# A change to a kernel

A Trainium2 kernel in Tile for eight cores. Each change is traced through the code before it is run; then its result is given, and at the end why.

## The inputs

From the reference program:

~~~python
kernel_name = 'mk_adj_resnorm_d1_adj_r2_81babd'
_drawn_inputs = setup_float32
def setup_float32(seed: int=0):
    np.random.seed(seed)
    _w = jnp.asarray
    def _rec_inputs():
        import jax
        import jax.numpy as jnp
        _gk = jax.random.key(0)
        x = -0.000929 + 1 * jax.random.normal(jax.random.fold_in(_gk, 1), (2048, 256), jnp.float32)
        _w = (1.0 + jnp.arange(2048, dtype=jnp.float32)) ** (-0.5)
        _w = _w / _w.mean()
        _pij = jnp.clip(0.0078125 * _w[:, None] * _w[None, :], 0.0, 1.0)
        _a = jax.random.uniform(jax.random.fold_in(_gk, 2), (2048, 2048)) < _pij
        _af = _a.astype(jnp.float32)
        _af = _af * jax.random.uniform(jax.random.fold_in(_gk, 3), (2048, 2048), jnp.float32, 0.05, 5.22011)
        adj = _af
        return (x, adj)
    x, adj = _rec_inputs()
    def _L0_gnn_setup():
        import jax, jax.numpy as jnp
        import numpy as np
        N = 1024
        HID = 256
        H = 8
        key = jax.random.key(0)
        ks = jax.random.split(key, 8)
        x = jax.random.normal(ks[0], (N, HID), dtype=jnp.float32)
        sp = jax.random.normal(ks[1], (N, N), dtype=jnp.float32)
        zero_mask = jax.random.uniform(ks[2], (N, N)) < 0.2
        spatial_encoding = jnp.where(zero_mask, 0.0, sp)
        edge_encoding = jax.random.normal(ks[3], (N, N), dtype=jnp.float32)
        s = 1.0 / np.sqrt(HID)
        Wq = jax.random.normal(ks[4], (HID, HID * H), dtype=jnp.float32) * s
        Wk = jax.random.normal(ks[5], (HID, HID * H), dtype=jnp.float32) * s
        Wv = jax.random.normal(ks[6], (HID, HID * H), dtype=jnp.float32) * s
        Wout = jax.random.normal(ks[7], (HID * H, HID), dtype=jnp.float32) * (1.0 / np.sqrt(HID * H))
        return {'x': x, 'spatial_encoding': spatial_encoding, 'edge_encoding': edge_encoding, 'Wq': Wq, 'Wk': Wk, 'Wv': Wv, 'Wout': Wout}
    _L0_gnn_all = _L0_gnn_setup()
    _L0_gnn_in = {k: v for k, v in _L0_gnn_all.items() if k in ('Wq', 'Wk', 'Wv', 'Wout')}
    del _L0_gnn_all
    return {'x': x, 'adj': adj, 'L0_gnn_Wq': _L0_gnn_in['Wq'], 'L0_gnn_Wk': _L0_gnn_in['Wk'], 'L0_gnn_Wv': _L0_gnn_in['Wv'], 'L0_gnn_Wout': _L0_gnn_in['Wout']}
def setup_float32(seed=0):
    import zlib
    import numpy as np
    out = dict(_drawn_inputs(seed))
    spreads = {}
    factors = {}
    for name, (base, spread) in spreads.items():
        noise = np.random.default_rng([zlib.crc32(name.encode()), seed]).standard_normal(out[name].shape)
        drawn = base * np.exp(spread * noise) if base else spread * noise
        out[name] = jnp.asarray(drawn.astype(out[name].dtype))
    for name, factor in factors.items():
        out[name] = (out[name] * factor).astype(out[name].dtype)
    return out
def setup_inputs():
    return {k: jnp.asarray(v).astype(jnp.bfloat16) for k, v in setup_float32(0).items()}
~~~

## The kernel

This version passes the check below.

~~~python
from contextlib import ExitStack
from concourse import bass, mybir, masks
AF = mybir.ActivationFunctionType
ALU = mybir.AluOpType
AX = mybir.AxisListType
BF = mybir.dt.bfloat16
F32 = mybir.dt.float32
N, D, H = 2048, 256, 8
GROUPS = [list(range(8))]
TINY = 1e-36
CUT = 96
PARTS = [[(0, 256)], [(CUT, 256), (0, CUT)]]
EPS = 1e-5
LIM_N = 800.0
LIM_A = 10.0
PIECES = [(0, 3), (3, 1)]
def input_shard_spec():
    ax = ("core_a", "core_b", "hbm")
    return {
        "x": (ax, None),
        "L0_gnn_Wout": (ax, None),
    }
def kernel(tc, ins, outs):
    nc = tc.nc
    x, adj = ins["x"], ins["adj"]
    wq, wk, wv, wo = (ins["L0_gnn_" + n] for n in ("Wq", "Wk", "Wv", "Wout"))
    out = outs[0]
    with ExitStack() as es:
        cst = es.enter_context(tc.sbuf_pool(name="cst", bufs=1))
        ppool = es.enter_context(tc.sbuf_pool(name="pp", bufs=2))
        small = es.enter_context(tc.sbuf_pool(name="small", bufs=2))
        ps_a = es.enter_context(tc.psum_pool(name="ps_a", bufs=4))
        ps_y = es.enter_context(tc.psum_pool(name="ps_y", bufs=4))
        x_sb = cst.tile([128, 2, D], BF, name="x_sb")
        W = {n: cst.tile([128, 2, N], BF, name=f"w{n}", tag=f"w{n}") for n in "qkv"}
        adj_sb = cst.tile([128, 8, 512], BF, name="adj_sb", tag="adj")
        wo_sb = cst.tile([128, 2, D], BF, name="wo_sb")
        xres = cst.tile([64, 4, D], BF, name="xres")
        xc = cst.tile([64, 4, D], F32, name="xc")
        xown = cst.tile([128, 4, D], BF, name="xown")
        eown = cst.tile([128, 4, 16, 64], BF, name="eown", tag="eown")
        eall = [cst.tile([128, 8, 16, 64], BF, name=f"eall{j}") for j in range(4)]
        yrecv = [cst.tile([64, 8, D], BF, name=f"yrecv{j}") for j in range(3)]
        spare = eall[0][:].rearrange("p r m n -> p (r m n)").rearrange("p (k r d) -> p k r d", k=4, r=8)
        oall = [spare[0:64, j] for j in range(3)]
        yrecv3 = [[cst.tile([128, n, c1 - c0], BF, name=f"yrecv3{i}{c0}") for c0, c1 in PARTS[i]]
                  for i, (_, n) in enumerate(PIECES)]
        oall3 = [spare[16 * b0:16 * (b0 + n), 3] for b0, n in PIECES]
        frecv = cst.tile([1, 8, 1], F32, name="frecv")
        es.enter_context(tc.manual_schedule())
        ident = cst.tile([128, 128], BF, name="ident")[:]
        nc.gpsimd.memset(ident, 0.0)
        nc.gpsimd.affine_select(
            out=ident, in_=ident, compare_op=ALU.not_equal, fill=1.0, base=0,
            pattern=[[-1, 128]], channel_multiplier=1)
        nc.scalar.preload_act_table_set("natural_log_exp_and_others")
        warm = cst.tile([128, 512], BF, name="warm")
        nc.vector.memset(warm[:], 0.0)
        def load_w(nm, w, lo, hi):
            nc.sync.dma_start(out=W[nm][:, :, lo:hi], in_=w[:, lo:hi].rearrange("(t p) d -> p t d", p=128))
        nc.sync.dma_start(out=x_sb[:], in_=x[:, :].rearrange("(t p) d -> p t d", p=128))
        load_w("q", wq, 0, 256)
        load_w("q", wq, 256, 512)
        load_w("q", wq, 512, 1024)
        load_w("q", wq, 1024, 2048)
        load_w("k", wk, 0, 1024)
        def load_adj(t):
            src = adj[bass.ds(pid * 256 + 128 * t, 128), :].rearrange("(f b) (q y) -> q b f y", b=32, q=4)
            for q in range(4):
                nc.sync.dma_start(out=adj_sb[32 * q:32 * q + 32, 4 * t:4 * t + 4, :], in_=src[q])
        load_w("k", wk, 1024, 2048)
        pid = nc.sync.partition_id()
        load_w("v", wv, 0, 1024)
        load_adj(0)
        nc.sync.dma_start(out=wo_sb[:], in_=wo[:, :].rearrange("(t p) d -> p t d", p=128))
        load_adj(1)
        load_w("v", wv, 1024, 2048)
        for s in range(8):
            nc.sync.dma_start(out=xown[16 * s:16 * s + 16], in_=x[192:256, :].rearrange("(b a) d -> a b d", a=16))
        def open_block(shared, sems):
            return es.enter_context(ExitStack()), tc.collective(
                replica_groups=GROUPS, shared_outs=[t[:] for t in shared], sems=sems)
        blk, c1 = open_block(eall, 3)
        cc = blk.enter_context(c1)
        esem = cc.sems
        wps = ps_a.tile([128, 512], F32, name="a")
        for i in range(4):
            nc.tensor.matmul(wps[:], lhsT=warm[:, 0:128], rhs=warm[:], start=True, stop=True)
        selw = cst.tile([128, 176], BF, name="selw")
        nc.vector.memset(selw[:], 0.0)
        with nc.allow_low_precision(reason="sums of one 1 and zeros"):
            nc.vector.tensor_reduce(out=selw[:, 32:48], in_=ident.rearrange("p (r a) -> p a r", a=16),
                                    op=ALU.add, axis=AX.X)
        epst = cst.tile([128, 1], F32, name="epst")
        nc.gpsimd.memset(epst[:], EPS)
        ones = cst.tile([128, 1], BF, name="ones")
        nc.gpsimd.memset(ones[:], 1.0)
        own16 = cst.tile([128, 16], BF, name="own16")
        nc.gpsimd.tensor_copy(own16[:], ident[:, bass.ds(nc.gpsimd.partition_id() * 16, 16)])
        mown = cst.tile([128, 4], F32, name="mown")
        own = cst.tile([128, 1], F32, name="own")
        xTk = cst.tile([128, 2, 256], BF, name="xTk")
        xTp = cst.tile([128, 2, 256], BF, name="xTp")
        pts = [ps_a.tile([128, 128], BF, name="a"), ps_a.tile([128, 128], BF, name="a"),
               ps_y.tile([128, 256], BF, name="y")]
        for t in range(2):
            nc.tensor.transpose(pts[t][:], x_sb[:, t, 0:128], ident)
        for t in range(2):
            nc.tensor.transpose(pts[2][:, t * 128:(t + 1) * 128], x_sb[:, t, 128:256], ident)
        def order_q(kb, t, src, cp):
            s0, s1 = (4 * t, 4 * t + 4) if t is not None else (0, 8)
            cp(xTp[:, kb, :].rearrange("p (g s a) -> p g s a", g=16, s=8)[:, :, s0:s1],
               src[:].rearrange("p (s g a) -> p g s a", s=s1 - s0, g=16))
        def order_k(kb, t, src, cp):
            q0, q1 = (2 * t, 2 * t + 2) if t is not None else (0, 4)
            cp(xTk[:, kb, :].rearrange("p (m q a) -> p q m a", m=16, q=4)[:, q0:q1],
               src[:].rearrange("p (q m a) -> p q m a", q=q1 - q0, m=16))
        order_q(0, 0, pts[0], nc.vector.tensor_copy)
        order_q(0, 1, pts[1], nc.vector.tensor_copy)
        order_q(1, None, pts[2], nc.scalar.copy)
        order_k(0, 0, pts[0], nc.vector.tensor_copy)
        order_k(0, 1, pts[1], nc.vector.tensor_copy)
        order_k(1, None, pts[2], nc.scalar.copy)
        qT = cst.tile([128, 2, N], BF, name="qT")
        kT = cst.tile([128, 2, N], BF, name="kT")
        def bank(i):
            return ps_a if i % 2 else ps_y
        def proj(nm, c, xt):
            i = c + (nm == "q")
            ps = bank(i).tile([128, 2, 256], F32, name="a", tag="a" if i % 2 else "y")
            for db in range(2):
                for kb in range(2):
                    nc.tensor.matmul(
                        ps[:, db, :],
                        lhsT=W[nm][:, kb, c * 256 + db * 128:c * 256 + db * 128 + 128],
                        rhs=xt[:, kb, :], start=kb == 0, stop=kb == 1)
            return ps
        def evac(i, o, a):
            if i % 2:
                nc.scalar.copy(o, a)
            else:
                nc.vector.tensor_copy(o, a)
        def spread(t, c):
            return t[:].rearrange("p t (i c) -> p t i c", c=8)[:, :, :, c]
        ets, nzs = {}, {}
        def e_exp(j):
            ets[j] = small.tile([128, 2, 512], BF, name="et")
            nc.scalar.activation(ets[j][:], adj_sb[:, 2 * j:2 * j + 2, :], AF.Exp, scale=2.0)
        def e_mask(j):
            nz = cst.tile([128, 2, 512], BF, name="nz", tag="nz")
            nc.vector.tensor_scalar(nz[:], adj_sb[:, 2 * j:2 * j + 2, :], 0.0, None, op0=ALU.not_equal)
            eng = nc.gpsimd if j else nc.vector
            eng.tensor_tensor(out=ets[j][:], in0=ets[j][:], in1=nz[:], op=ALU.mult)
        def e_turn(j):
            nc.vector.transpose(
                out=eown[:, j].rearrange("p m (f b) -> p f m b", f=2),
                in_=ets[j][:].rearrange("p f (m a) -> p f m a", a=32))
        def e_send(j):
            cc.remote_dma_broadcast_einops(
                eall[j][:].rearrange("p r m n -> p r (m n)"),
                eown[:, j].rearrange("p m n -> p (m n)"),
                remote_sem=esem[min(j, 2)], repeat="R p f -> S p R f")
            if j < 2:
                cc.wait_inc(esem[j], 16, acquire=[eall[j][:]])
            elif j == 3:
                cc.wait_inc(esem[2], 32, acquire=[eall[2][:], eall[3][:]])
        def half_rows(t, ap):
            return ap.rearrange("p (g s a) -> p g s a", g=16, s=8)[:, :, 4 * t:4 * t + 4]
        q0 = {(db, t): bank(db).tile([128, 128], F32, name="q0", tag="a" if db else "y")
              for t in range(2) for db in range(2)}
        for kb in range(2):
            for t in range(2):
                for db in range(2):
                    nc.tensor.matmul(q0[db, t][:], lhsT=W["q"][:, kb, db * 128:db * 128 + 128],
                                     rhs=half_rows(t, xTp[:, kb, :]), start=kb == 0, stop=kb == 1)
        for t in range(2):
            for db in range(2):
                evac(db, half_rows(t, spread(qT, 0)[:, db]),
                     q0[db, t][:].rearrange("p (g s a) -> p g s a", g=16, s=4))
        for c in range(1, 8):
            ps = proj("q", c, xTp)
            evac(c, spread(qT, c), ps[:])
        for c in range(8):
            ps = proj("k", c, xTk)
            evac(c, spread(kT, c), ps[:])
        e_exp(0)
        P = {}
        ysend = {}
        rc_end = cst.tile([128, 4], F32, name="rc_end")
        yp = {}
        def s_mm(j, mb):
            if mb == 0:
                P[j] = ppool.tile([128, 16, 512], BF, name="P")
            ps = ps_a.tile([128, 512], F32, name="a")
            for db in range(2):
                nc.tensor.matmul(ps[:], lhsT=kT[:, db, mb * 128:(mb + 1) * 128],
                                 rhs=qT[:, db, j * 512:(j + 1) * 512], start=db == 0, stop=db == 1)
            nc.scalar.activation(P[j][:, mb, :], ps[:], AF.Exp, scale=1.0 / 16)
        def mask(j, mb):
            pv = P[j][:, mb, :].rearrange("p (b s a) -> p b s a", b=4, s=8)
            ev = eall[j][:, :, mb, :].rearrange("p r (b a) -> p b r a", b=4)
            nc.vector.tensor_tensor(out=pv, in0=pv, in1=ev, op=ALU.mult)
        def av(j, b, m4):
            if m4 == 0:
                yp[j, b] = ps_y.tile([128, 512], F32, name="y")
                if b == 0:
                    ysend[j] = small.tile([128, 4, D], BF, name="ysend")
            for mb in range(4 * m4, 4 * m4 + 4):
                nc.tensor.matmul(yp[j, b][:, 0:D + 1], lhsT=P[j][:, mb, b * 128:(b + 1) * 128],
                                 rhs=vp[:, mb, :], start=mb == 0, stop=mb == 15)
            if m4 == 3:
                y = yp[j, b]
                rc = small.tile([128, 1], F32, name="rc")
                nc.vector.tensor_scalar_max(rc[:], y[:, D:D + 1], TINY)
                nc.vector.reciprocal(rc[:], rc[:])
                if (j, b) == (3, 0):
                    tts[2] = add_b(add_a(yrecv[2], nc.vector, BF), xc[:, 2], nc.vector)
                if j < 3:
                    nc.vector.tensor_scalar_mul(ysend[j][:, b, :], y[:, 0:D], rc[:])
                else:
                    nc.vector.scalar_tensor_tensor(out=ysend[3][:, b, :], in0=y[:, 0:D], scalar=rc[:],
                                                   in1=xadd[:, b], op0=ALU.mult, op1=ALU.add)
        def av_end(b, m8):
            hi = m8 < 2
            c0, c1 = (CUT, D + 1) if hi else (0, CUT)
            if m8 % 2 == 0:
                yp[b, hi] = ps_y.tile([128, 512], F32, name="y")
            y, rc = yp[b, hi], rc_end[:, b:b + 1]
            for mb in range(8 * (m8 % 2), 8 * (m8 % 2) + 8):
                nc.tensor.matmul(y[:, c0:c1], lhsT=P[3][:, mb, 128 * b:128 * b + 128], rhs=vp[:, mb, c0:c1],
                                 start=mb == 0, stop=mb == 15)
            if m8 == 1:
                nc.vector.tensor_scalar_max(rc, y[:, D:D + 1], TINY)
                nc.vector.reciprocal(rc, rc)
            if m8 % 2:
                c1 = min(c1, D)
                nc.vector.scalar_tensor_tensor(out=ysend[3][:, b, c0:c1], in0=y[:, c0:c1], scalar=rc,
                                               in1=xadd[:, b, c0:c1], op0=ALU.mult, op1=ALU.add)
        def ln(t1, rows, o, late=False):
            sqj = small.tile([64, D], BF, name="sqj")
            ss = small.tile([64, 1], F32, name="ss")
            nc.scalar.activation(sqj[0:rows], t1, AF.Square, accum_out=ss[0:rows])
            if late:
                nc.scalar.activation(ss[0:rows], ss[0:rows], AF.Abs_reciprocal_sqrt, bias=epst[0:rows], scale=1.0 / D)
            else:
                nc.scalar.activation(ss[0:rows], ss[0:rows], AF.Ln, bias=epst[0:rows], scale=1.0 / D)
                nc.scalar.activation(ss[0:rows], ss[0:rows], AF.Exp, scale=-0.5)
            nc.scalar.activation(o, t1, AF.Identity, scale=ss[0:rows])
        def centre(t, to, rows, n):
            mu = small.tile([128, 4], F32, name="mu")
            nc.vector.tensor_reduce(out=mu[0:rows, 0:n], in_=t, op=ALU.add, axis=AX.X)
            nc.vector.tensor_scalar_mul(mu[0:rows, 0:n], mu[0:rows, 0:n], -1.0 / D)
            for i in range(n):
                nc.vector.tensor_scalar(to[:, i], t[:, i], mu[0:rows, i:i + 1], None, op0=ALU.add)
        def ln_out(t1, rows, oa, sem, late=False):
            o = small.tile([64, D], BF, name="o")
            ln(t1, rows, o[0:rows], late)
            cc.remote_dma_broadcast_einops(oa, o[0:rows], remote_sem=sem, repeat="R p f -> S p R f")
        def store(oa, dst, parts=1):
            for r in range(0, 8, 8 // parts):
                nc.sync.dma_start(out=dst[:, r:r + 8 // parts], in_=oa[:, r:r + 8 // parts])
        def send(j):
            cc.remote_dma_broadcast_einops(
                yrecv[j][:], ysend[j][:], remote_sem=ysem[j],
                rearrange="R (S a) b c -> S (b a) R c")
            cc.wait_inc(ysem[j], 16, acquire=[yrecv[j][:]])
        tts = {}
        def add_a(yr, eng, dt=F32):
            tt = cst.tile([64, 7, D], F32, name="tt", tag="adj")
            t4 = cst.tile([64, 4, D], dt, name="t4", tag="t4")
            eng.tensor_tensor(out=t4[:], in0=yr[:, 0:4], in1=yr[:, 4:8], op=ALU.add)
            eng.tensor_tensor(out=tt[:, 4:6], in0=t4[:, 0:2], in1=t4[:, 2:4], op=ALU.add)
            return tt
        def add_b(tt, xr, eng):
            eng.tensor_tensor(out=tt[:, 6], in0=tt[:, 4], in1=xr, op=ALU.add)
            eng.tensor_tensor(out=tt[:, 6], in0=tt[:, 6], in1=tt[:, 5], op=ALU.add)
            return tt[:, 6]
        def out_rows(j):
            return out[:, :].rearrange("(r j p) d -> j p r d", r=8, j=4)[j]
        def fin_ln(j):
            ln_out(tts[j], 64, oall[j], osem[0])
            if j == 1:
                cc.wait_inc(osem[0], 32, acquire=[oall[0], oall[1]])
                store(oall[0], out_rows(0), parts=2)
                store(oall[1], out_rows(1))
        def send3(i, part=0):
            b0, n = PIECES[i]
            c0, c1 = PARTS[i][part]
            yr = yrecv3[i][part]
            sem = ysem[3 + i + part]
            cc.remote_dma_broadcast_einops(
                yr[:], ysend[3][:, b0:b0 + n, c0:c1], remote_sem=sem,
                rearrange="R (S a) b c -> S (R a) b c")
            if i:
                cc.wait_inc(sem, 16, acquire=[yr[:]])
            else:
                cc.wait_inc(sem, 32, acquire=[yr[:], oall[2]])
                store(oall[2], out_rows(2))
        r3 = {}
        HD = D // 2
        def red3(i, k, part=0):
            b0, n = PIECES[i]
            c0, c1 = PARTS[i][part]
            if (i, k) not in r3:
                r3[i, k] = ps_y.tile([128, HD], F32, name="y") if k else ps_a.tile([128, D], F32, name="a")
            lo = max(c0, HD * k)
            dst = r3[i, k][:, lo - HD * k:c1 - HD * k]
            for b in range(n):
                nc.tensor.matmul(dst, lhsT=selw[:, 32 - 16 * b:160 - 16 * b],
                                 rhs=yrecv3[i][part][:, b, lo - c0:c1 - c0], start=b == 0, stop=b == n - 1)
        rs3 = {}
        def fin3_a(i):
            rows = 16 * PIECES[i][1]
            sqj = small.tile([64, D], BF, name="sqj")
            ss = rs3[i] = small.tile([64, 1], F32, name="rs3")
            nc.scalar.activation(sqj[0:rows], r3[i, 0][0:rows], AF.Square, accum_out=ss[0:rows])
            nc.scalar.activation(ss[0:rows], ss[0:rows], AF.Abs_reciprocal_sqrt, bias=epst[0:rows], scale=1.0 / D)
        def fin3_b(i):
            b0, n = PIECES[i]
            rows = 16 * n
            o = small.tile([64, D], BF, name="o")
            nc.scalar.activation(o[0:rows, 0:HD], r3[i, 0][0:rows, 0:HD], AF.Identity, scale=rs3[i][0:rows])
            nc.vector.tensor_scalar_mul(o[0:rows, HD:D], r3[i, 1][0:rows], rs3[i][0:rows])
            cc.remote_dma_broadcast_einops(oall3[i], o[0:rows], remote_sem=osem[1 + i], repeat="R p f -> S p R f")
            cc.wait_inc(osem[1 + i], 16, acquire=[oall3[i]])
            store(oall3[i], out[:, :].rearrange("(r g) d -> g r d", r=8)[192 + 16 * b0:192 + 16 * (b0 + n)])
        vT = cst.tile([128, 2, N], BF, name="vT", tag="wq")
        vp = cst.tile([128, 16, D + 1], BF, name="vp", tag="wk")
        def v1(c):
            ps = proj("v", c, xTk)
            evac(c in (1, 3, 5), spread(vT, c), ps[:])
        def v2(c):
            ps = bank(c).tile([128, 2, 256], F32, name="a", tag="a" if c % 2 else "y")
            for hf in range(2):
                for db in range(2):
                    nc.tensor.matmul(ps[:, hf, :], lhsT=vT[:, db, (2 * c + hf) * 128:(2 * c + hf + 1) * 128],
                                     rhs=wo_sb[:, db, :], start=db == 0, stop=db == 1)
            evac(c, vp[:, 2 * c:2 * c + 2, 0:D], ps[:])
        stat = cst.tile([128, 1], F32, name="stat")
        flag = cst.tile([128, 33], BF, name="flag")
        sq = {}
        psn = {}
        sqa = cst.tile([128, 8, 512], BF, name="sqa", tag="sqa")
        sqf = sqa[:].rearrange("p f y -> p (f y)")
        def bound_adj():
            nc.gpsimd.tensor_tensor(out=sqa[:], in0=adj_sb[:], in1=adj_sb[:], op=ALU.mult)
        def bound_adj_mid(i):
            half = sqf[:, N * i:N * i + N]
            nc.vector.tensor_scalar(half, half, LIM_A * LIM_A, None, op0=ALU.is_gt)
            if i == 0:
                return
            w = N
            while w >= 256:
                nc.gpsimd.tensor_tensor(out=sqf[:, 0:w], in0=sqf[:, 0:w], in1=sqf[:, w:2 * w], op=ALU.add)
                w //= 2
        def bound_adj_end():
            nc.vector.tensor_reduce(out=stat[:], in_=sqf[:, 0:256], op=ALU.max, axis=AX.X)
            nc.vector.tensor_scalar(flag[:, 32:33], stat[:], 0.0, None, op0=ALU.is_gt)
        def sq_part(nm, i):
            if i == 0:
                sq[nm] = cst.tile([128, 2, N], BF, name="sq", tag="wv" if nm == "k" else "eown")
            src = qT[:] if nm == "q" else kT[:]
            cs = slice(512 * i, 512 * i + 512)
            t = sq[nm]
            nc.vector.tensor_tensor(out=t[:, :, cs], in0=src[:, :, cs], in1=src[:, :, cs], op=ALU.mult)
            nc.vector.tensor_tensor(out=t[:, 0, cs], in0=t[:, 0, cs], in1=t[:, 1, cs], op=ALU.add)
        def norms(lo, hi):
            if lo == 0:
                psn[0] = ps_a.tile([128, 32], F32, name="a")
            for i in range(lo, hi):
                nc.tensor.matmul(psn[0][:, i:i + 1], lhsT=sq["kq"[i // 16]][:, 0, 128 * (i % 16):128 * (i % 16) + 128],
                                 rhs=ones[:], start=True, stop=True)
        fsend = cst.tile([1, 1], F32, name="fsend")
        fint = cst.tile([1, 1], mybir.dt.int32, name="fint")
        fsum = cst.tile([1, 1], F32, name="fsum")
        def flag_own():
            nc.vector.tensor_scalar(flag[:, 0:32], psn[0][:], LIM_N, None, op0=ALU.is_gt)
        def flag_send():
            ps = ps_a.tile([128, 64], F32, name="a")
            nc.tensor.matmul(ps[0:1, 0:33], lhsT=ones[:], rhs=flag[:], start=True, stop=True)
            nc.vector.tensor_reduce(out=fsend[:], in_=ps[0:1, 0:33], op=ALU.max, axis=AX.X)
            cc.remote_dma_broadcast_einops(frecv[:], fsend[:], remote_sem=fsem, repeat="R p f -> S p R f")
            cc.wait_inc(fsem, 16, acquire=[frecv[:]])
        def flag_all():
            nc.vector.tensor_reduce(out=fsum[:], in_=frecv[:, :, 0], op=ALU.max, axis=AX.X)
            nc.vector.tensor_scalar_min(fint[:], fsum[:], 1.0)
        def flag_value():
            return nc.values_load(fint[0:1, 0:1], min_val=0, max_val=1)
        def exact():
            ysl = cst.tile([128, 16, D], BF, name="ysl", tag="wv")
            with tc.For_i(0, 16, 1) as g:
                L = ppool.tile([128, N], F32, name="L", tag="P")
                w = ppool.tile([128, 4, N], BF, name="w", tag="P")
                at, mk, pn = w[:, 0], w[:, 1], w[:, 2]
                pT = w[:, 3].rearrange("p (m n) -> p m n", m=16)
                for s in range(8):
                    nc.gpsimd.dma_start(out=w[16 * s:16 * s + 16, 2], in_=adj[bass.ds(g * 16 + 256 * s, 16), :])
                for k in range(4):
                    ps = ps_a.tile([128, 512], F32, name="a")
                    for db in range(2):
                        nc.tensor.matmul(ps[:], lhsT=qT[:, db, bass.ds(g * 128, 128)],
                                         rhs=kT[:, db, 512 * k:512 * k + 512],
                                         start=db == 0, stop=db == 1)
                    nc.scalar.activation(L[:, 512 * k:512 * k + 512], ps[:], AF.Copy, scale=1.0 / 16)
                for q in range(4):
                    nc.vector.tensor_copy(at.rearrange("p (m q a) -> p q m a", m=16, q=4)[:, q],
                                          pn.rearrange("p (q m a) -> p q m a", m=16, q=4)[:, q])
                nc.vector.scalar_tensor_tensor(out=L[:], in0=at, scalar=2.0, in1=L[:], op0=ALU.mult, op1=ALU.add)
                nc.vector.tensor_scalar(mk, at, 0.0, None, op0=ALU.not_equal)
                nc.vector.tensor_tensor(out=L[:], in0=L[:], in1=mk, op=ALU.mult)
                nc.vector.tensor_scalar(at, mk, 0.0, None, op0=ALU.is_equal)
                nc.vector.scalar_tensor_tensor(out=L[:], in0=at, scalar=-1e6, in1=L[:], op0=ALU.mult, op1=ALU.add)
                mx = small.tile([128, 1], F32, name="mx")
                nc.vector.tensor_reduce(out=mx[:], in_=L[:], op=ALU.max, axis=AX.X)
                nc.vector.tensor_scalar_mul(mx[:], mx[:], -1.0)
                sm = small.tile([128, 1], F32, name="sm")
                nc.scalar.activation(pn, L[:], AF.Exp, bias=mx[:], accum_out=sm[:])
                nc.vector.tensor_tensor(out=pn, in0=pn, in1=mk, op=ALU.mult)
                for k in range(2):
                    pt = ps_y.tile([128, 8, 128], BF, name="y")
                    for i in range(8):
                        m = (8 * k + i) * 128
                        nc.tensor.transpose(pt[:, i, :], pn[:, m:m + 128], ident)
                    nc.vector.tensor_copy(pT[:, 8 * k:8 * k + 8, :], pt[:])
                y = ps_y.tile([128, 512], F32, name="y")
                for mb in range(16):
                    nc.tensor.matmul(y[:, 0:D], lhsT=pT[:, mb, :], rhs=vp[:, mb, 0:D], start=mb == 0, stop=mb == 15)
                nc.vector.reciprocal(sm[:], sm[:])
                nc.vector.tensor_scalar_mul(ysl[:, bass.ds(g, 1), :].rearrange("p g d -> p (g d)"), y[:, 0:D], sm[:])
            quart = [eall[1 + k // 4][0:64, :, k % 4 * 4:k % 4 * 4 + 4, :].rearrange("p r m n -> p r (m n)")
                     for k in range(8)]
            land, gath = quart[0:4], quart[4:8]
            slow, c2 = open_block(eall[1:3], 2)
            cc = slow.enter_context(c2)
            slow_a, slow_b = cc.sems
            for j in range(4):
                cc.remote_dma_broadcast_einops(land[j], ysl[:, 4 * j:4 * j + 4, :], remote_sem=slow_a,
                                               rearrange="R (S a) b c -> S (b a) R c")
            cc.wait_inc(slow_a, 64, acquire=land)
            osl = cst.tile([64, 4, D], BF, name="osl")
            centre(xres[:, 3:4], xc[:, 3:4], 64, 1)
            for j in range(4):
                ln(add_b(add_a(land[j], nc.vector), xc[:, j], nc.vector), 64, osl[:, j])
            for j in range(4):
                cc.remote_dma_broadcast_einops(gath[j], osl[:, j], remote_sem=slow_b, repeat="R p f -> S p R f")
            cc.wait_inc(slow_b, 64, acquire=gath)
            for j in range(4):
                nc.gpsimd.dma_start(out=out[:, :].rearrange("(r j p) d -> j p r d", r=8, j=4)[j], in_=gath[j])
            slow.close()
        nc.vector.memset(vp[:, :, D:D + 1], 1.0)
        v1(0)
        e_mask(0)
        v1(1)
        for c in range(2, 8):
            for mb in {2: (0,), 3: (1,), 4: (2, 3), 5: (4,), 6: (), 7: (5,)}[c]:
                s_mm(0, mb)
            v1(c)
            if c == 2:
                e_turn(0)
                e_send(0)
            if c == 3:
                e_exp(1)
                e_mask(1)
            if c == 4:
                centre(wo_sb[:], wo_sb[:], 128, 2)
        s_mm(0, 6)
        s_mm(0, 7)
        e_turn(1)
        e_send(1)
        nc.gpsimd.dma_start(out=xres[:], in_=x[:, :].rearrange("(j p) d -> p j d", p=64))
        for c in range(8):
            v2(c)
            s_mm(0, 8 + c)
            if c == 1:
                e_exp(2)
                e_mask(2)
            if c == 4:
                e_turn(2)
                e_send(2)
                bound_adj()
            if c >= 1:
                mask(0, 2 * c - 2)
                mask(0, 2 * c - 1)
        mask(0, 14)
        mask(0, 15)
        for j in range(4):
            for st in range(16):
                if j < 3:
                    s_mm(j + 1, st)
                    if st >= 1:
                        mask(j + 1, st - 1)
                if j == 3 and st >= 8:
                    av_end(st // 4, st % 4)
                    if st == 13:
                        send3(1, 0)
                else:
                    av(j, st // 4, st % 4)
                if j == 0:
                    if st == 1:
                        e_exp(3)
                        e_mask(3)
                    if st == 5:
                        e_turn(3)
                        e_send(3)
                        blk.close()
                        blk, c1 = open_block(yrecv + oall[0:2], 4)
                        cc = blk.enter_context(c1)
                        ysem, osem = list(cc.sems[0:3]), [cc.sems[3]]
                    if st in (3, 6, 11, 13):
                        sq_part("k", {3: 0, 6: 1, 11: 2, 13: 3}[st])
                    if st in (8, 9):
                        bound_adj_mid(st - 8)
                if j == 1:
                    if st in (2, 5, 9, 12):
                        sq_part("q", {2: 0, 5: 1, 9: 2, 12: 3}[st])
                    if st == 1:
                        centre(xres[:, 0:3], xc[:, 0:3], 64, 3)
                    if st == 8:
                        bound_adj_end()
                        nc.vector.tensor_reduce(out=own[:], in_=own16[:], op=ALU.add, axis=AX.X)
                        xadd = cst.tile([128, 4, D], F32, name="xadd", tag="sqa")
                    if st in (9, 10, 11, 12):
                        nc.scalar.activation(xadd[:, st - 9], xown[:, st - 9], AF.Identity,
                                             accum_out=mown[:, st - 9:st - 8])
                if j == 2:
                    if st == 0:
                        nc.gpsimd.tensor_scalar(mown[:], mown[:], own[:], -1.0 / D, op0=ALU.mult, op1=ALU.mult)
                    if st in (1, 2, 3, 4):
                        nc.scalar.activation(xadd[:, st - 1], xown[:, st - 1], AF.Identity, scale=own[:],
                                             bias=mown[:, st - 1:st])
                if j == 3 and st == 0:
                    nc.scalar.preload_act_table_set("abs_reciprocal_sqrt_and_small")
                if j in (1, 2):
                    if st == 5:
                        tts[j - 1] = add_b(add_a(yrecv[j - 1], nc.gpsimd), xc[:, j - 1], nc.gpsimd)
                    if st == 12 - j:
                        fin_ln(j - 1)
                if j == 3:
                    if st == 11:
                        ln_out(tts[2], 64, oall[2], ysem[3], late=True)
                        send3(0)
            if j < 3:
                mask(j + 1, 15)
                send(j)
            if j == 2:
                blk.close()
                blk, c1 = open_block([yr for t in yrecv3 for yr in t] + oall[2:3] + oall3 + [frecv], 6)
                cc = blk.enter_context(c1)
                ysem += cc.sems[0:3]
                osem += cc.sems[3:5]
                fsem = cc.sems[5]
        send3(1, 1)
        red3(0, 0)
        fin3_a(0)
        red3(0, 1)
        fin3_b(0)
        norms(0, 16)
        red3(1, 0, 0)
        red3(1, 0, 1)
        fin3_a(1)
        red3(1, 1, 0)
        norms(16, 32)
        flag_own()
        fin3_b(1)
        flag_send()
        flag_all()
        blk.close()
        bad = flag_value()
        with tc.If(bad > 0, preferred_fallthrough_block=False):
            exact()
~~~

## The check

Each version is built for the chip and then run in the instruction-level simulator with its race detector on. The run must end, and the outputs must be finite and agree with the reference within bounds. A version can fail by a data race, a semaphore race, a deadlock, NaN or inf, wrong values, a read of memory that it has not written, or a refusal by the build. The simulator fills memory that was never written with NaN and refuses most reads of bytes that still belong to an earlier tile. Tile gives a tile its slot at its first write; tiles of one tag take their slots in the order in which the code first writes them, while other ready work may be reordered; a deadlock over slots is found when the kernel is built.

## Change 1, to the kernel above

~~~diff
--- before.py
+++ after.py
@@ -101,30 +101,35 @@
         own = cst.tile([128, 1], F32, name="own")
         xTk = cst.tile([128, 2, 256], BF, name="xTk")
         xTp = cst.tile([128, 2, 256], BF, name="xTp")
-        pts = [ps_a.tile([128, 128], BF, name="a"), ps_a.tile([128, 128], BF, name="a"),
-               ps_y.tile([128, 256], BF, name="y")]
+        def bank(i):
+            return ps_a if i % 2 else ps_y
+        SPAN = ((0, 64), (64, 128), (128, 256))
+        pts = {(kb, t): bank(1 - kb).tile([128, 128], BF, name="xt", tag="y" if kb else "a")
+               for t in range(2) for kb in range(2)}
+        def turned(kb, p0, p1):
+            t = p0 // 128
+            return pts[kb, t][:, p0 - 128 * t:p1 - 128 * t]
+        for p0, p1 in SPAN:
+            for kb in range(2):
+                rows = slice(p0 % 128, p0 % 128 + p1 - p0)
+                nc.tensor.transpose(turned(kb, p0, p1), x_sb[rows, p0 // 128, kb * 128:kb * 128 + 128],
+                                    ident[rows, rows])
+        def part_q(ap, p0, p1):
+            return ap.rearrange("p (g s a) -> p g s a", g=16, s=8)[:, :, p0 // 32:p1 // 32]
+        def order_q(kb, p0, p1, cp):
+            cp(part_q(xTp[:, kb, :], p0, p1),
+               turned(kb, p0, p1).rearrange("p (s g a) -> p g s a", s=(p1 - p0) // 32, g=16))
+        def order_k(kb, p0, p1, cp):
+            cp(xTk[:, kb, :].rearrange("p (m q a) -> p q m a", m=16, q=4)[:, p0 // 64:p1 // 64],
+               turned(kb, p0, p1).rearrange("p (q m a) -> p q m a", q=(p1 - p0) // 64, m=16))
+        for p0, p1 in SPAN:
+            order_q(0, p0, p1, nc.vector.tensor_copy)
+            order_q(1, p0, p1, nc.scalar.copy)
         for t in range(2):
-            nc.tensor.transpose(pts[t][:], x_sb[:, t, 0:128], ident)
-        for t in range(2):
-            nc.tensor.transpose(pts[2][:, t * 128:(t + 1) * 128], x_sb[:, t, 128:256], ident)
-        def order_q(kb, t, src, cp):
-            s0, s1 = (4 * t, 4 * t + 4) if t is not None else (0, 8)
-            cp(xTp[:, kb, :].rearrange("p (g s a) -> p g s a", g=16, s=8)[:, :, s0:s1],
-               src[:].rearrange("p (s g a) -> p g s a", s=s1 - s0, g=16))
-        def order_k(kb, t, src, cp):
-            q0, q1 = (2 * t, 2 * t + 2) if t is not None else (0, 4)
-            cp(xTk[:, kb, :].rearrange("p (m q a) -> p q m a", m=16, q=4)[:, q0:q1],
-               src[:].rearrange("p (q m a) -> p q m a", q=q1 - q0, m=16))
-        order_q(0, 0, pts[0], nc.vector.tensor_copy)
-        order_q(0, 1, pts[1], nc.vector.tensor_copy)
-        order_q(1, None, pts[2], nc.scalar.copy)
-        order_k(0, 0, pts[0], nc.vector.tensor_copy)
-        order_k(0, 1, pts[1], nc.vector.tensor_copy)
-        order_k(1, None, pts[2], nc.scalar.copy)
+            order_k(0, 128 * t, 128 * t + 128, nc.vector.tensor_copy)
+            order_k(1, 128 * t, 128 * t + 128, nc.scalar.copy)
         qT = cst.tile([128, 2, N], BF, name="qT")
         kT = cst.tile([128, 2, N], BF, name="kT")
-        def bank(i):
-            return ps_a if i % 2 else ps_y
         def proj(nm, c, xt):
             i = c + (nm == "q")
             ps = bank(i).tile([128, 2, 256], F32, name="a", tag="a" if i % 2 else "y")
@@ -164,19 +169,20 @@
                 cc.wait_inc(esem[j], 16, acquire=[eall[j][:]])
             elif j == 3:
                 cc.wait_inc(esem[2], 32, acquire=[eall[2][:], eall[3][:]])
-        def half_rows(t, ap):
-            return ap.rearrange("p (g s a) -> p g s a", g=16, s=8)[:, :, 4 * t:4 * t + 4]
         q0 = {(db, t): bank(db).tile([128, 128], F32, name="q0", tag="a" if db else "y")
               for t in range(2) for db in range(2)}
-        for kb in range(2):
-            for t in range(2):
+        for p0, p1 in SPAN:
+            for kb in range(2):
                 for db in range(2):
-                    nc.tensor.matmul(q0[db, t][:], lhsT=W["q"][:, kb, db * 128:db * 128 + 128],
-                                     rhs=half_rows(t, xTp[:, kb, :]), start=kb == 0, stop=kb == 1)
+                    nc.tensor.matmul(q0[db, p0 // 128][:, p0 % 128:p0 % 128 + p1 - p0],
+                                     lhsT=W["q"][:, kb, db * 128:db * 128 + 128],
+                                     rhs=part_q(xTp[:, kb, :], p0, p1), start=kb == 0, stop=kb == 1)
         for t in range(2):
             for db in range(2):
-                evac(db, half_rows(t, spread(qT, 0)[:, db]),
-                     q0[db, t][:].rearrange("p (g s a) -> p g s a", g=16, s=4))
+                h = 2 - t
+                evac(db, part_q(spread(qT, 0)[:, db], 128 * t, 128 * t + 128).rearrange(
+                    "p g (h s) a -> p g h s a", h=h),
+                    q0[db, t][:].rearrange("p (h g s a) -> p g h s a", h=h, g=16, a=2))
         for c in range(1, 8):
             ps = proj("q", c, xTp)
             evac(c, spread(qT, c), ps[:])
~~~

### Trace

1. The hunks, in order.
 - `bank` moves up.
 - `pts` becomes four [128,128] BF tiles, two in `ps_a` tag "a" (kb=0) and two in `ps_y` tag "y" (kb=1).
 - Transposes run per `SPAN` (0,64), (64,128), (128,256), with row slices of `x_sb` and `ident`.
 - `order_q` copies per span, on vector for kb=0 and on scalar for kb=1.
 - `order_k` copies per 128 tokens.
 - `half_rows` goes; `part_q` replaces it in the `q0` matmuls, now per span.
 - The `q0` evacuation splits t=0 into h=2 blocks.
 - No semaphore, collective or DMA line changes.

2. Slots. In `ps_a` the first writes are `wps`, `pts[0,0]`, `pts[0,1]`, `q0[1,0]`, `q0[1,1]`. With bufs=4 the fifth takes the slot of `wps`, whose only accesses are the four warm matmuls ahead of it on the PE. In `ps_y` they are `pts[1,0]`, `pts[1,1]`, `q0[0,0]`, `q0[0,1]`, then `proj("q", 1)` (i=2, tag "y"), which takes the slot of `pts[1,0]`. The last readers of that tile are `order_q(1,64,128)` and `order_k(1,0,128)` on scalar, both written before that projection and dependent only on transposes. No cycle over slots forms.

3. Does the span indexing cover every token?
 - For (0,64), `turned` gives columns 0:64 and splits them as s=2, g=16, a=2; `part_q` takes s 0:2 of 8.
 - For (64,128), columns 64:128 go to s 2:4.
 - For (128,256), t=1 and columns 0:128 go to s 4:8.
 - Token 32s+2g+a reaches position 16g+2s+a, as in the old full copies.
 - `order_k` at t=0 takes q 0:2 with a=4, and at t=1 q 2:4.
 All 256 columns of `xTp` and `xTk` are written before they are read.

4. Does the new evacuation put columns where the matmuls left them? `q0[db,0]` columns 0:64 hold (g, s=0..1, a), and 64:128 hold (g, s=2..3, a). Reading `(h g s a)` with h=2, g=16, a=2 yields s=2. The destination splits its four s values as (h s), so h=1, s=0 is old s=2: it matches. At t=1, h=1 and s=4, one plain block. The pattern has four free dimensions; the Trainium skill's page on SBUF describes an operand as a 4-D list of steps and counts with a separate channel count, and adjacent s and a merge besides. The shape and order agree on both sides.

5. Do the two groups in `q0[db,0]` damage each other? The order is span 0: kb0 db0, kb0 db1, kb1 db0, kb1 db1, then span 1 likewise. The first group in columns 0:64 is finished before the second group's start in columns 64:128. That start clears bits over the bank but not data, and columns 0:64 receive no further matmul. Each group's kb=1 matmul finds its own bits set. The accumulation is sound.

6. Operands of a partial transpose. For (64,128), `rows` is 64:128, so the input is `x_sb[64:128, 0, ...]`, [64,128], with `ident[64:128, 64:128]`, a 64×64 identity on the same partitions. The output is [128,64] BF at byte 128 of each partition, word-aligned and of even count, so the pairwise 2-byte writes land properly. Types and shapes fit.

7. Which part of the array do these transposes use? Span (0,64) contracts over partitions 0..63, so it sits in the row tile starting at 0. Span (64,128) contracts over 64..127, the row tile starting at 64. Span (128,256) uses all 128 rows and writes `pts[kb,1]`, another bank.

8. Who writes the bank of `pts[0,0]`? The PE order is (0,64) kb0, (0,64) kb1, (64,128) kb0, (64,128) kb1, then the full spans. The first and third write `pts[0,0]`, columns 0:64 and 64:128 on all 128 partitions; the second and fourth do the same in `pts[1,0]`. A [128,128] BF tile takes 256 bytes, within one 2 KiB bank. So each of these banks receives two PE writes from different row tiles, in all four quadrants.

9. Is that pair ordered? The Trainium skill's page on PSUM says that different row tiles may not access one PSUM bank at the same time, that software must prevent it, and that such a pair raises the collision error even between two TensorE writes. Disjoint columns do not help, since the collision is by bank and quadrant. The page on TensorE says matmuls in different row groups run concurrently, with starts about 4 ns apart; completion in program order does not keep their write streams apart.

10. Is there a wait between them? Both read `x_sb`, loaded by one DMA, and `ident`. Between the two writers of `pts[0,0]` stands only a transpose on row tile 0 into the other bank. The vector and scalar copies out of `pts` come after all six transposes. Tile gives two PE instructions in one bank queue order only, which is enough except across row tiles. Nothing on the page separates them. The old code had only full 128-row transposes, including the two that shared `pts[2]`, so it never met this.

11. The rest, briefly. The copies of `order_q` read the bank after both halves, and Tile serializes engines sharing a bank. `q0` matmuls use full 128-row operands. Vector and scalar write different kb halves of `xTp`. These close.

12. Weighing. Layout, slots and accumulation hold. The pair in `pts[kb,0]` from row tiles 0 and 64 has no order beyond the queue, on every schedule, and is met near the start. The forecast is a PSUM bank conflict reported as a race; the remaining doubt is whether the detector tells row tiles apart on one engine, since values would otherwise come out right.

Verdict before the run: it fails with a data race (chance of passing: 30 in 100).

### Result

The version failed with a data race.

~~~text
concourse.bass_interp.WorkerRaceCondition: Worker process crashed during simulation: 1 (exit code 1), 2 (exit code 1), 3 (exit code 1), 4 (exit code 1), 5 (exit code 1), 6 (exit code 1), 7 (exit code 1), 8 (exit code 1)
Worker 1 raised bass_rust.PsumBankConflict: PSUM bank conflict (core 0): PE WRITE(xt_191) and the earlier PE WRITE(xt_191) both use PSUM bank 3, partitions 0-31, and nothing orders them: the earlier instruction is PE instruction #10 and engine PE is only synchronized with PE instructions through #0. PSUM collision: two Tensor Engine matmuls from different row tiles (stationary operands at SBUF partitions 0 and 64, tiling mode 64x128) write the same PSUM bank quadrant (partitions 0-127 and 0-127) without ordering. The PE array runs different row tiles of one tiling mode concurrently; on trn2 th [cut]
Prior Instruction I-195 :  PE Matmult wait:S[Pool_88]>=2 out=[dt.bfloat16@xt_191_set:[[128, 128], [1, 64]]] in=[dt.bfloat16@ident_132_set:[[128, 64], [1, 64]], dt.bfloat16@x_sb_109_set:[[512, 64], [1, 128]]] start_tensor_calc=True stop_tensor_calc=True is_transpose=True tile_size=(64, 128) tile_position=(0, 0) ldweights=False  layer=timed_kernel
Current Instruction I-197 :  PE Matmult out=[dt.bfloat16@xt_191_set+64:[[128, 128], [1, 64]]] in=[dt.bfloat16@ident_132_set+8256:[[128, 64], [1, 64]], dt.bfloat16@x_sb_109_set+32768:[[512, 64], [1, 128]]] start_tensor_calc=True stop_tensor_calc=True is_transpose=True tile_size=(64, 128) tile_position=(64, 0) ldweights=False  update:S[PE_88]+=7 layer=timed_kernel
Prior Instruction Traceback:
File "kernel.py", line 115, in kernel
nc.tensor.transpose(turned(kb, p0, p1), x_sb[rows, p0 // 128, kb * 128:kb * 128 + 128],
Fi
~~~

## Trying a fix

Steps 8 to 10 found this fault: I-195 and I-197 write `xt_191`, bank 3, from stationary operands at partitions 0 and 64 in mode 64x128, unordered. A repair must give each span its own PSUM tile; `order_k` must then copy per span.

~~~diff
--- before.py
+++ after.py
@@ -105,9 +105,8 @@
             return ps_a if i % 2 else ps_y
         SPAN = ((0, 64), (64, 128), (128, 256))
-        pts = {(kb, t): bank(1 - kb).tile([128, 128], BF, name="xt", tag="y" if kb else "a")
-               for t in range(2) for kb in range(2)}
+        pts = {(kb, p0): bank(1 - kb).tile([128, p1 - p0], BF, name="xt", tag="y" if kb else "a")
+               for p0, p1 in SPAN for kb in range(2)}
         def turned(kb, p0, p1):
-            t = p0 // 128
-            return pts[kb, t][:, p0 - 128 * t:p1 - 128 * t]
+            return pts[kb, p0][:]
         for p0, p1 in SPAN:
             for kb in range(2):
@@ -126,7 +125,7 @@
             order_q(0, p0, p1, nc.vector.tensor_copy)
             order_q(1, p0, p1, nc.scalar.copy)
-        for t in range(2):
-            order_k(0, 128 * t, 128 * t + 128, nc.vector.tensor_copy)
-            order_k(1, 128 * t, 128 * t + 128, nc.scalar.copy)
+        for p0, p1 in SPAN:
+            order_k(0, p0, p1, nc.vector.tensor_copy)
+            order_k(1, p0, p1, nc.scalar.copy)
         qT = cst.tile([128, 2, N], BF, name="qT")
         kT = cst.tile([128, 2, N], BF, name="kT")
~~~

Row tiles 0 and 64 now write separate live tiles, hence separate banks. `ps_a` holds `wps` and three transposes, `ps_y` three; `q0[1,1]` and `q0[0,1]` reuse first-span slots only after copies written earlier, so no slot cycle forms. The q ranges 0:1, 1:2, 2:4 cover `xTk`. The remaining risk is a second fault hidden behind the first, perhaps in the split `q0` evacuation; it looks small. Chance of passing: 88 in 100.

The patched version passed the check.

The run confirms that separate tiles for the two row tiles end the collision, and that the slots and `q0` evacuation pass; the patched version was not run on a chip. It cures the fault. The price is two more PSUM tiles and six `order_k` copies instead of four. "A repair must give each span its own PSUM tile" is too strong: of the spans of one `kb`, only (0,64) and (64,128) need separate banks, as long as nothing orders their writes, and contracting over all 128 partitions would also do.

## Why change 1 failed

The deciding rule is in the message and in the Trainium skill's PSUM page: different row tiles may not write one bank quadrant at once, and software must order them. Before the change, every transpose into `pts` contracted over all 128 partitions, so queue order was enough.

A chip is exposed too: for two such writes that page reports error 1004 at four or more fp32 columns per matmul, and silently wrong sums at one or two. This kernel on a chip was not run.

The trace in hindsight. The forecast was right. Steps 7 to 10 decided it and hold: two row tiles, one bank, and queue order as the only order between them. The column maps of steps 3 and 4 and the accumulation of step 5 fit the patched version's pass; its slot order is not that of step 2, so the pass does not test step 2. The result settles step 12's doubt: the detector does tell row tiles apart on one engine. The forecast rested on no left-out lines and on no guess about them.

To carry over. When a change slices a matmul's or transpose's contraction partitions, so that two TensorE writes come from different row tiles of one tiling mode, check whether their outputs share a PSUM bank quadrant, because neither queue order nor disjoint columns separates them.
